# A change to a kernel

A Trainium2 kernel in raw Bass. Each change is traced through the code before it is run; then its result is given, and at the end why.

## The inputs

From the reference program:

~~~python
kernel_name = 'mk_flamingo_gated_d4_seqx_r8_8bc4fb'
~~~

The reference program's inputs, by name, type and shape:

~~~text
x: float32 [16, 128, 256]
ctx_2048: float32 [16, 128, 256]
g_xattn: float32 [4]
g_ffn: float32 [4]
L0_xattn_ssm_kernel: float32 [16, 256]
L0_xattn_D: float32 [16]
L0_ffn_router_w: float32 [64, 256]
L0_ffn_gate_up_proj: float32 [64, 128, 256]
L0_ffn_down_proj: float32 [64, 256, 64]
L0_ffn_shared_gate_w: float32 [64, 256]
L0_ffn_shared_up_w: float32 [64, 256]
L0_ffn_shared_down_w: float32 [256, 64]
L0_ffn_shared_expert_gate_w: float32 [1, 256]
L1_xattn_Wq: float32 [256, 256]
L1_xattn_Wk: float32 [256, 256]
L1_xattn_Wv: float32 [256, 256]
L1_ffn_router_w: float32 [256, 8]
L1_ffn_w1: float32 [8, 256, 1024]
L1_ffn_w2: float32 [8, 512, 256]
L1_ffn_w_gate: float32 [256, 1024]
L1_ffn_w_up: float32 [256, 1024]
L1_ffn_w_down: float32 [1024, 256]
L2_xattn_Wq: float32 [256, 256]
L2_xattn_bq: float32 [256]
L2_xattn_Wkv: float32 [256, 512]
L2_xattn_bkv: float32 [512]
L2_xattn_Wp: float32 [256, 256]
L2_xattn_bp: float32 [256]
L2_ffn_W1: float32 [1024, 256]
L2_ffn_b1: float32 [1024]
L2_ffn_W2: float32 [256, 1024]
L2_ffn_b2: float32 [256]
L2_ffn_s_act1: float32 [1]
L2_ffn_s_act2: float32 [1]
L3_ffn_w1: float32 [1024, 256]
L3_ffn_w2: float32 [256, 1024]
~~~

## The kernel

This version passes the check below. Parts that the changes do not touch are left out, as marked.

~~~python
from contextlib import ExitStack, contextmanager
import numpy as np
import concourse.bass as bass
from concourse import mybir
F32 = mybir.dt.float32
F16 = mybir.dt.float16
BF16 = mybir.dt.bfloat16
ALU = mybir.AluOpType
ACT = mybir.ActivationFunctionType
AXX = mybir.AxisListType.X
P = 128
NB = 16
D = 256
KT = D // P
T = NB * P
# ... lines 16 to 19 left out
    sh = Shared()
    def sb(n, shape, dt=F32):
        return ctx.enter_context(nc.sbuf_tensor(n, shape, dt))
    sh.X = sb("X", [P, NB, D])
    sh.H = sb("H", [P, NB, D])
    sh.gates = sb("gates", [P, 8])
    graw = sb("graw", [P, 8])
    sh.eps = sb("eps", [P, 1])
    sh.ident = sb("ident", [P, P])
    sh.ident16 = sb("ident16", [P, P], BF16)
    sh.identh = sb("identh", [P, P], F16)
# ... lines 31 to 50 left out
    sh.graw = graw
# ... lines 52 to 56 left out
class Layernorm:
    def __init__(self, nc, ctx, sh, name):
        self.nc, self.sh = nc, sh
# ... lines 60 to 63 left out
        self.std = ctx.enter_context(nc.sbuf_tensor(name + "_std", [P, NB], F32))
        self.rstd = ctx.enter_context(nc.sbuf_tensor(name + "_rstd", [P, NB], F32))
# ... lines 66 to 81 left out
    def pair(self, dve, p):
# ... lines 83 to 92 left out
    def whole(self, eng):
        eng.wait_ge(self.s_norm, NB)
def long_convolution(nc, sh, x, ctx_flip, ctxT_flip, ssm_pad, ssm_D):
    NH, HD = 16, 8
    W = D + P
    HG = 2
    NG = NH // HG
    NP = NG // 2
    CG = 32 // HD
    R = 3 * HD
    Q = 4
    NS, NA = 3, 6
# ... lines 105 to 108 left out
    with ExitStack() as ctx:
        def sb(n, shape, dt=F32):
            return ctx.enter_context(nc.sbuf_tensor("conv_" + n, shape, dt))
# ... lines 112 to 118 left out
        parts = sb("parts", [P, 4, NB, D], F16)
# ... lines 120 to 129 left out
        rows = nc.dram_tensor("conv_rows", [4, NB, P, D], F16, kind="Internal").ap()
        gate = sh.gates[:, 0:1]
        S = ctx.enter_context(nc.psum_tensor("conv_S", [P, NS, HG, 512], F32))
# ... lines 133 to 145 left out
        with nc.Block() as block:
            @block.sync
            def _(sp):
                def first(c):
# ... lines 150 to 182 left out
            def _(act):
# ... lines 184 to 190 left out
                def queries(c):
                    act.wait_ge(s_shift, c + 1)
                    for t in range(c * Q, c * Q + Q):
                        nc.scalar.activation(sh.H[:, t, :], sh.X[:, t, :], ACT.Identity, bias=shift[:, t:t + 1],
                                             scale=rstd[:, t:t + 1]).then_inc(s_norm, 1)
                    act.wait_ge(s_norm, c * Q + Q)
                    nc.scalar.activation(parts[:, 0, quarter(c), :], sh.H[:, quarter(c), :], ACT.Copy).then_inc(s_qhi, 1)
                def values(b):
                    if b % Q == 0:
                        act.wait_ge(s_vt[b // Q], 16)
                    if b >= 2:
                        act.wait_ge(s_Y, (b - 1) * NP)
                    for mt in range(KT):
                        flat = vpad[:, b % 2, mt, :, :].rearrange("p h c -> p (h c)")
                        dst = bass.AP(flat.tensor, flat.offset, [flat.ap[0], [P + HD, NH], [1, HD]])
                        nc.scalar.activation(dst, vt[:, b, mt, :].rearrange("p (h j) -> p h j", j=HD), ACT.Copy).then_inc(s_vpad, 1)
# ... lines 207 to 254 left out
            def _(dve):
# ... lines 256 to 277 left out
                def output(b):
                    dve.wait_ge(s_Y, (b + 1) * NP)
                    nc.vector.scalar_tensor_tensor(out=sh.X[:, b, :], in0=Y[:, b % 2, 0:D], scalar=gate,
                                                   in1=sh.X[:, b, :], op0=ALU.mult, op1=ALU.add).then_inc(s_res, 1)
# ... lines 282 to 310 left out
            def _(pe):
                def scores(k):
# ... lines 313 to 324 left out
                def values(q):
                    b, p = divmod(q, NP)
                    if p == 0:
                        pe.wait_ge(s_vpad, 2 * b + 2)
                        if b >= 2:
                            pe.wait_ge(s_res, b - 1)
                    for k in (2 * q, 2 * q + 1):
                        pe.wait_ge(s_Ap if by_pool[k] else s_Ad, counted(k))
                    for mt in range(KT):
                        for cg in range(4):
                            k, h = 2 * q + cg % 2, cg * CG + p
                            at = slice(cg * 32, cg * 32 + 32)
                            a = A[:, k % NA, cg // 2, :]
                            last = nc.tensor.matmul(Y[at, b % 2, mt * P:D], vpad[:, b % 2, mt, h, at], a[:, mt * D:D + mt * P],
                                                    start=mt == 0 and p == 0, stop=mt == 1 and p == NP - 1, skip_group_check=True)
                    last.then_inc(s_Y, 1)
# ... lines 341 to 349 left out
class Transposed:
    PAIRS = NB // 2
    def __init__(self, nc, ctx, sh, name, norm=None):
        self.nc, self.sh, self.norm = nc, sh, norm
        self.s_hi, self.s_lo, self.s_T, self.s_even, self.s_odd = (
            nc.alloc_semaphore(name=f"{name}_{n}") for n in ("hi", "lo", "T", "even", "odd"))
        self.parts = ctx.enter_context(nc.sbuf_tensor(name + "_parts", [P, 2, 2, 2, D], F16))
# ... lines 357 to 366 left out
    def target(self, p, par):
# ... lines 368 to 371 left out
        nc, sh = self.nc, self.sh
# ... lines 373 to 388 left out
        nc, sh = self.nc, self.sh
# ... lines 390 to 420 left out
    def whole(self, eng):
        eng.wait_ge(self.s_even, self.PAIRS + 2)
        eng.wait_ge(self.s_odd, self.PAIRS + 2)
class NormTransposed:
# ... lines 425 to 427 left out
    BANKS = 4
    def __init__(self, nc, ctx, sh, name):
        self.nc, self.sh = nc, sh
# ... lines 431 to 434 left out
        self.std, self.rstd, self.shift = (ctx.enter_context(nc.sbuf_tensor(f"{name}_{x}", [P, NB], F32)) for x in ("std", "rstd", "shift"))
# ... lines 436 to 438 left out
    def target(self, part, p):
# ... lines 440 to 443 left out
        nc, sh = self.nc, self.sh
# ... lines 445 to 470 left out
    def scalar(self, act):
        nc, sh = self.nc, self.sh
# ... lines 473 to 476 left out
        def normalise(c):
            act.wait_ge(self.s_shift, c + 1)
            for t in range(c * self.Q, (c + 1) * self.Q):
                nc.scalar.activation(sh.H[:, t, :], sh.X[:, t, :], ACT.Identity, bias=self.shift[:, t:t + 1],
                                     scale=self.rstd[:, t:t + 1]).then_inc(self.s_norm, 1)
# ... lines 482 to 510 left out
    def whole(self, eng):
        eng.wait_ge(self.s_lo, self.PAIRS)
# ... lines 513 to 533 left out
        self.experts, self.top, self.tiles, self.rows, self.chunk = experts, top, tiles, rows, chunk
# ... lines 535 to 537 left out
class ExpertWeights:
    FIRST = 3
    def __init__(self, nc, ctx, sh, m, w, name):
        self.nc, self.sh, self.m, self.w = nc, sh, m, w
# ... lines 542 to 544 left out
        sh.W = ctx.enter_context(nc.sbuf_tensor(name, [P, m.tiles + 2 * m.chunk, 2, TW], F16))
# ... lines 546 to 548 left out
    def parts(self, i, part):
# ... lines 550 to 573 left out
def route(nc, sh, m, hT, load, router, weights_T, name):
# ... lines 575 to 577 left out
    with ExitStack() as ctx:
        def sb(n, shape, dt=F32):
            return ctx.enter_context(nc.sbuf_tensor(f"{name}_{n}", shape, dt))
# ... lines 581 to 587 left out
        chosen = sb("chosen", [P, NB, 8])
# ... lines 589 to 681 left out
def experts(nc, sh, m, load, weights_T, gate, name):
    CT = 512
# ... lines 684 to 686 left out
    with ExitStack() as ctx:
        def sb(n, shape, dt=F32):
            return ctx.enter_context(nc.sbuf_tensor(f"{name}_{n}", shape, dt))
# ... lines 690 to 699 left out
        O = ctx.enter_context(nc.psum_tensor(name + "_O", [P, CT // P, D], F32))
        s_wb, s_G, s_U, s_sg, s_t1, s_a, s_hi, s_lo, s_O = map(sems2, ("wb", "G", "U", "sg", "t1", "a", "hi", "lo", "O"))
        s_res = nc.alloc_semaphore(name=name + "_res")
# ... lines 703 to 721 left out
        with nc.Block() as block:
            @block.sync
            def _(sp):
                def step(c, f, u, n):
# ... lines 726 to 732 left out
            def _(act):
                def step(f, u, n, split=None):
# ... lines 735 to 750 left out
            def _(dve):
                def step(f, u, n, split=None):
# ... lines 753 to 771 left out
                def output(c):
                    u = (NF - 1) % 2
                    dve.wait_ge(s_O[u], (c + 1) * uses[u] + 1)
                    xs = sh.X[:, bass.ds(c * (CT // P), CT // P), :]
                    nc.vector.scalar_tensor_tensor(out=xs, in0=O[:, :, :], scalar=gate, in1=xs, op0=ALU.mult,
                                                   op1=ALU.add).then_inc(s_res, 1)
# ... lines 778 to 847 left out
def rms_attention(nc, sh, ctxT, weights, gate, clear):
    NH, HD = 32, 8
    SLOT = 32
    GH = P // SLOT
    NG = NH // GH
    HALF = NG // 2
# ... lines 854 to 857 left out
    RING = 3
    with ExitStack() as ctx:
        def sb(n, shape, dt=F32, where=ctx):
            return where.enter_context(nc.sbuf_tensor("rms_" + n, shape, dt))
# ... lines 862 to 868 left out
        nothing = sb("nothing", [P, clear.shape[1]], F16)
# ... lines 870 to 884 left out
        with ExitStack() as inner:
# ... lines 886 to 891 left out
            sq = sb("sq", [P, 2, 2 * D], F32, inner)
# ... lines 893 to 928 left out
            with nc.Block() as block:
# ... lines 930 to 956 left out
                def _(act):
# ... lines 958 to 966 left out
                    for t in range(NB):
# ... lines 968 to 976 left out
                        if t % QT == 1 and t > QT:
                            c = t // QT - 1
                            act.wait_ge(s_ss, (c + 1) * QT)
                            nc.scalar.activation(root[:, c * QT:(c + 1) * QT, :], ss[:, c * QT:(c + 1) * QT, :], ACT.Sqrt, bias=eps6[:, 0:1],
                                                 scale=1.0 / HD).then_inc(s_root, 1)
                    act.wait_ge(s_ss, NB)
                    nc.scalar.activation(root[:, NB - QT:NB, :], ss[:, NB - QT:NB, :], ACT.Sqrt, bias=eps6[:, 0:1],
                                         scale=1.0 / HD).then_inc(s_root, 1)
# ... lines 985 to 1014 left out
        qT = sb("qT", [P, 2, NG, P], F16)
        kT = sb("kT", [P, 2, NG, P], F16)
# ... lines 1017 to 1021 left out
        S = ctx.enter_context(nc.psum_tensor("rms_S", [P, 2, 2, HALF, P], F32))
        O = ctx.enter_context(nc.psum_tensor("rms_O", [P, 2, HALF, P], F32))
        B = ctx.enter_context(nc.psum_tensor("rms_B", [P, HALF, GH, SLOT], F32))
        s_TQ, s_TK, s_qT, s_kT, s_S, s_E, s_O, s_oT, s_B, s_inv, s_on, s_res = map(sem, (
            "TQ", "TK", "qT", "kT", "S", "E", "O", "oT", "B", "inv", "on", "res"))
        ROUNDS = NB * NR
        with nc.Block() as block:
# ... lines 1029 to 1036 left out
            def _(pe):
# ... lines 1038 to 1049 left out
                def scores(n):
# ... lines 1051 to 1062 left out
                def values(t, half):
                    if half == 0:
                        pe.wait_ge(s_vx, t + 1)
                    pe.wait_ge(s_E, t * NR + half * 2 + 2)
                    if t:
                        pe.wait_ge(s_oT, 2 * (t - 1) + half + 1)
                    for i in range(HALF):
                        for j in range(GH):
                            at = slice(j * SLOT, (j + 1) * SLOT)
                            last = nc.tensor.matmul(O[at, half, i, :], vx[:, t % 2, (half * HALF + i) * GH + j, :], E[:, half * 2 + j // 2, j % 2, i, :],
                                                    start=True, stop=True, skip_group_check=True)
                    last.then_inc(s_O, 1)
# ... lines 1075 to 1126 left out
            def _(dve):
                def keys(t):
                    dve.wait_ge(s_TK, t + 1)
                    if t >= 2:
                        dve.wait_ge(s_S, (t - 1) * NR)
                    nc.vector.tensor_copy(kT[:, t % 2, :, :], TT[:, :, :]).then_inc(s_kT, 1)
                def evacuate(t, half):
# ... lines 1134 to 1137 left out
                    nc.vector.tensor_copy(oT[:, half, :, :], O[:, half, :, :]).then_inc(s_oT, 1)
                def output(t, half):
                    n = 2 * t + half
                    heads = B[:, :, :, :].rearrange("p i j s -> p (i j) s")
                    dve.wait_ge(s_B, n + 1)
                    nc.vector.reciprocal(inv[:, half, :], heads[:, :, HD]).then_inc(s_inv, 1)
                    dve.wait_ge(s_inv, n + 1)
                    nc.vector.tensor_tensor(on[:, half, :, :], heads[:, :, 0:HD], inv[:, half, :].unsqueeze(2).to_broadcast([P, NH // 2, HD]),
                                            ALU.mult).then_inc(s_on, 1)
                    dve.wait_ge(s_on, n + 1)
                    xs = sh.X[:, t, half * P:(half + 1) * P]
                    nc.vector.scalar_tensor_tensor(out=xs, in0=on[:, half, :, :].rearrange("p h d -> p (h d)"), scalar=gate, in1=xs,
                                                   op0=ALU.mult, op1=ALU.add).then_inc(s_res, 1)
# ... lines 1151 to 1163 left out
def sparse_mixture(nc, sh, w, router, xs_rows, ys_rows, gate, name):
    NE, NT, NS = 8, 40, 8
    CT = 512
# ... lines 1167 to 1169 left out
    EARLY = 4
    with ExitStack() as ctx:
        def sb(n, shape, dt=F32):
            return ctx.enter_context(nc.sbuf_tensor(f"{name}_{n}", shape, dt))
# ... lines 1174 to 1176 left out
        parts = sh.H[:, :, :].rearrange("p t d -> p (t d)").bitcast(F16).rearrange("p (t a d) -> p t a d", t=NB, a=2)
# ... lines 1178 to 1186 left out
        chosen = sb("chosen", [P, NB, 8])
# ... lines 1188 to 1198 left out
        before = sb("before", [P, NE, NE])
# ... lines 1200 to 1212 left out
        O = ctx.enter_context(nc.psum_tensor(name + "_O", [P, 4, D], F32))
# ... lines 1214 to 1233 left out
        def splits(i):
            first = EARLY + (3 * i if i < 4 else 12 + 2 * (i - 4))
# ... lines 1236 to 1240 left out
        with nc.Block() as block:
# ... lines 1242 to 1260 left out
            def _(pool):
# ... lines 1262 to 1271 left out
                for t in range(NB):
                    for j in range(2):
                        nc.gpsimd.indirect_dma_start(
                            out=xs_rows, out_offset=bass.IndirectOffsetOnAxis(ap=slot[:, j, t:t + 1], axis=0),
                            in_=parts[:, t, :, :].rearrange("p a d -> p (a d)"), in_offset=None).then_inc(s_sc, 16)
# ... lines 1277 to 1287 left out
            def _(act):
                act.wait_ge(s_mv, NB)
                nc.scalar.activation(std[:, :], mv[:, :, 1], ACT.Sqrt, bias=sh.eps[:, 0:1]).then_inc(s_std, 1)
                act.wait_ge(s_rw, 16)
                nc.scalar.activation(rwp[:, 0, :, :], rw[:, :, :], ACT.Copy).then_inc(s_rhi, 1)
                def high(t):
                    act.wait_ge(s_norm, t + 1)
                    nc.scalar.activation(parts[:, t, 0, :], Hs[:, t // 2 % 2, t % 2, :], ACT.Copy).then_inc(s_hi, 1)
# ... lines 1296 to 1312 left out
                def evacuate(s):
# ... lines 1314 to 1316 left out
                    nc.scalar.activation(ys[:, s % 2, :, :], O[:, s % 2 * 2:s % 2 * 2 + 2, :], ACT.Copy).then_inc(s_y, 1)
# ... lines 1318 to 1331 left out
            def _(dve):
# ... lines 1333 to 1343 left out
                def normalise(p):
# ... lines 1345 to 1347 left out
                    for t in (2 * p, 2 * p + 1):
                        dve.wait_ge(s_hi, t + 1)
                        nc.vector.tensor_tensor(parts[:, t, 1, :], Hs[:, p % 2, t % 2, :], parts[:, t, 0, :], ALU.subtract).then_inc(s_lo, 1)
# ... lines 1351 to 1411 left out
                def output(c):
                    x = sh.X[:, 4 * c:4 * c + 4, :]
                    nc.vector.scalar_tensor_tensor(out=x, in0=O[:, :, :], scalar=gate, in1=x, op0=ALU.mult, op1=ALU.add).then_inc(s_res, 1)
                    dve.wait_ge(s_res, c + 1)
# ... lines 1416 to 1454 left out
            def _(pe):
# ... lines 1456 to 1492 left out
                def up_slots(i, out, base, first):
                    s, pair = slots(i)
# ... lines 1495 to 1536 left out
                def down_slots(i):
                    s, pair = slots(i)
# ... lines 1539 to 1571 left out
        self.nc, self.sh, self.ints, self.ready = nc, sh, ints, ready
# ... lines 1573 to 1591 left out
class QuantisedWeights:
# ... lines 1593 to 1595 left out
        def sb(n, shape, dt=F32):
            return ctx.enter_context(nc.sbuf_tensor("qf_" + n, shape, dt))
# ... lines 1598 to 1606 left out
        def sb(n, shape, dt=F32):
            return ctx.enter_context(nc.sbuf_tensor("qf_" + n, shape, dt))
# ... lines 1609 to 1621 left out
    def greatest(self, pool):
# ... lines 1623 to 1661 left out
def quantised_attention(nc, sh, a, gate, next_weights, next_gate):
    NH, HD = 16, 16
    SLOT = 2 * HD
    GH = P // SLOT
    NG = NH // GH
    LN255 = float(np.log(255.0))
    with ExitStack() as ctx:
        def sb(n, shape, dt=F32, where=ctx):
            return where.enter_context(nc.sbuf_tensor("qa_" + n, shape, dt))
        def sem(n):
            return nc.alloc_semaphore(name="qa_" + n)
        qT = sb("qT", [P, NG, T], F16)
        kT = sb("kT", [P, NG, T], F16)
        V = sb("V", [P, NB, D], BF16)
        sq = sb("sq", [P, NB, NH])
        wp = sb("wp", [P, 2, KT * D], F16)
        Q, PAIRS = 4, NB // 2
        with ExitStack() as inner:
# ... lines 1680 to 1683 left out
            rows = sb("rows", [1, 2, D], F32, inner)
# ... lines 1685 to 1714 left out
            def target(part, p):
# ... lines 1716 to 1727 left out
            with nc.Block() as block:
                @block.sync
                def _(sp):
# ... lines 1731 to 1733 left out
                    sp.dma_start(rows[:, 0, :], a["qa_bq"].partition_broadcast(1)).then_inc(s_b, 16)
                    sp.dma_start(rows[:, 1, :], a["qa_bk"].partition_broadcast(1)).then_inc(s_b, 16)
# ... lines 1736 to 1744 left out
                def _(pool):
# ... lines 1746 to 1748 left out
                    def weights_low(parts, source, hi, lo):
                        pool.wait_ge(hi, 1)
                        nc.gpsimd.tensor_tensor(parts[:, 1, :], source[:, :], parts[:, 0, :], ALU.subtract).then_inc(lo, 1)
# ... lines 1752 to 1760 left out
                    nc.gpsimd.tensor_copy(rows16[:, 0, :, :], rows[:, :, :]).then_inc(s_rhi, 1)
                    pool.wait_ge(s_rhi, 1)
                    nc.gpsimd.tensor_tensor(rows16[:, 1, :, :], rows[:, :, :], rows16[:, 0, :, :], ALU.subtract).then_inc(s_rlo, 1)
# ... lines 1764 to 1778 left out
                def _(pe):
                    def project(p, which, parts, w, done):
                        for i in range(2):
                            t = 2 * p + i
                            out = QP[:, p % 2, i, :]
                            for part in range(2):
                                nc.tensor.matmul(out, ones[0:1, :], rows16[0:1, part, which, :], start=part == 0, stop=False, skip_group_check=True)
                            n = 0
                            for xp, wp_ in PRODUCTS:
                                for k in range(KT):
                                    last = nc.tensor.matmul(out, parts[:, xp, k, t * P:(t + 1) * P], w[:, wp_, k * D:(k + 1) * D],
# ... lines 1790 to 1802 left out
                    def values(n):
                        m, c = divmod(n, Q)
                        if n >= 2:
                            pe.wait_ge(s_evv, n - 1)
                        i = 0
                        for wpart, xpart in PRODUCTS:
                            for k in range(KT):
                                last = nc.tensor.matmul(VP[:, n % 2, :], wv[:, wpart, k * D + m * P:k * D + (m + 1) * P], cT[:, xpart, k, columns(c)],
                                                        start=i == 0, stop=i == 5)
                                i += 1
                        last.then_inc(s_mmv, 1)
                    def rows_turned(p):
# ... lines 1815 to 1817 left out
                        for i in range(2):
                            for k in range(KT):
                                last = nc.tensor.transpose(HT[:, p % 2, k, i, :], sh.H[:, 2 * p + i, k * P:(k + 1) * P], sh.ident[:, :])
# ... lines 1821 to 1852 left out
                    for p in range(PAIRS):
                        values(p)
# ... lines 1855 to 1868 left out
                def _(act):
                    def weights_high(parts, source, ready, n, hi):
                        act.wait_ge(ready, n)
                        nc.scalar.activation(parts[:, 0, :], source[:, :], ACT.Copy).then_inc(hi, 1)
# ... lines 1873 to 1875 left out
                    def deviations(c):
                        act.wait_ge(s_mv, (c + 1) * Q)
                        nc.scalar.activation(std[:, quarter(c)], mv[:, quarter(c), 1], ACT.Sqrt, bias=sh.eps[:, 0:1]).then_inc(s_std, 1)
                    def normalise(t):
                        act.wait_ge(s_shift, t // Q + 1)
                        nc.scalar.activation(sh.H[:, t, :], sh.X[:, t, :], ACT.Identity, bias=shift[:, t:t + 1], scale=rstd[:, t:t + 1]).then_inc(s_norm, 1)
                    def value_columns(n):
                        m, c = divmod(n, Q)
                        act.wait_ge(s_mmv, n + 1)
                        nc.scalar.activation(vT[:, m, columns(c)], VP[:, n % 2, :], ACT.Identity, bias=bv[:, m:m + 1]).then_inc(s_evv, 1)
                    def high(p):
                        act.wait_ge(s_T, p + 1)
                        nc.scalar.activation(target(0, p), turned(p), ACT.Copy).then_inc(s_hi, 1)
                    pairs = kT[:, :, :].rearrange("p g (b c r) -> p g b c r", c=P, r=2)
# ... lines 1890 to 1898 left out
                    def queries_turned(p):
                        act.wait_ge(s_Tq, p + 1)
                        nc.scalar.activation(qT[:, :, 2 * p * P:(2 * p + 2) * P].rearrange("p g (i q) -> p i g q", i=2),
# ... lines 1902 to 1926 left out
                def _(dve):
# ... lines 1928 to 1940 left out
                    def low(p):
                        dve.wait_ge(s_hi, p + 1)
                        nc.vector.tensor_tensor(target(1, p), turned(p), target(0, p), ALU.subtract).then_inc(s_lo, 1)
# ... lines 1944 to 1960 left out
                    def queries(p):
# ... lines 1962 to 1964 left out
                        divided(p, sq, rq, 4e-8, s_evq)
# ... lines 1966 to 2000 left out
                    low(5)
                    next_weights.integers(dve, 0)
                    next_weights.hidden_bias(dve)
                    low(6)
                    next_weights.output_bias(dve)
                    low(7)
                    value_integers()
                    for m in range(KT):
                        nc.vector.tensor_scalar(wpf[:, m * D:(m + 1) * D], wpf[:, m * D:(m + 1) * D], sv[:, m:m + 1], None, ALU.mult).then_inc(s_wps, 1)
                    for p in range(PAIRS):
                        queries(p)
                        if p == 3:
                            next_weights.divided(dve, 1)
                        if p == 4:
                            next_weights.rounded(dve, 1)
                        if p == 5:
                            next_weights.integers(dve, 1)
                    dve.wait_ge(s_wphi, 1)
                    nc.vector.tensor_tensor(wp[:, 1, :], wpf[:, :], wp[:, 0, :], ALU.subtract)
# ... lines 2020 to 2029 stand in the diff
        U8, U16 = mybir.dt.uint8, mybir.dt.uint16
        e8 = sb("e8", [P, RING, T], U8)
        eT = sb("eT", [P, RING, NB // 2, P], U16)
# ... lines 2033 to 2044 stand in the diff
                    for u in range(units):
                        sp.wait_ge(s_E, u + 1)
                        if u >= RING:
                            sp.wait_ge(s_cast, u - RING + 1)
                        sp.dma_start_transpose(eT[:, u % RING, :, :], e8[:, u % RING, :].bitcast(U16)).then_inc(s_X[u % RING], 16)
                @block.gpsimd
                def _(pool):
                    for u in range(units):
                        pool.wait_ge(s_X[u % RING], 16 * (u // RING + 1))
                        if u >= RING:
                            pool.wait_ge(s_V, u - RING + 1)
                        pairs = eT[:, u % RING, :, :].rearrange("p b q -> p (b q)").bitcast(U8).rearrange("p (b q r) -> p b r q", q=P, r=2)
# ... lines 2057 to 2074 stand in the diff
                        if h == 0 and t >= 2:
                            pe.wait_ge(s_o, t - 1)
                        for b in range(NB):
# ... lines 2078 to 2098 stand in the diff
                            if u >= RING:
                                act.wait_ge(s_X[u % RING], 16 * (u // RING))
                            nc.scalar.activation(e8[:, u % RING, :], scores[:, u % RING, :], ACT.Exp, bias=nb[:, p % 2, i:i + 1],
                                                 accum_out=sums[:, u:u + 1]).then_inc(s_E, 1)
                            if u % NH == LAG - 1 and u >= NH:
                                output(u // NH - 1)
# ... lines 2105 to 2121 stand in the diff
    with ExitStack() as ctx:
        def sb(n, shape, dt=F32):
            return ctx.enter_context(nc.sbuf_tensor("qa_" + n, shape, dt))
        def sem(n):
            return nc.alloc_semaphore(name="qa_out_" + n)
        inv = sb("inv", [P, NB, heads])
        TP = ctx.enter_context(nc.psum_tensor("qa_oT_TP", [P, 3, KT, 2, P], F32))
        Q = ctx.enter_context(nc.psum_tensor("qa_out", [P, 3, 2, D], F32))
        s_inv, s_scaled, s_T, s_hi, s_lo, s_mm, s_res = map(sem, ("inv", "scaled", "T", "hi", "lo", "mm", "res"))
        def target(part, p):
            return sh.hT[:, part, :, 2 * p * P:(2 * p + 2) * P]
        def turned(p):
            return TP[:, p % 3, :, :, :].rearrange("p k i q -> p k (i q)")
        with nc.Block() as block:
            @block.gpsimd
            def _(pool):
                pool.wait_ge(s_inv, 1)
                for t in range(NB):
                    h = sh.H[:, t, :].rearrange("p (h d) -> p h d", h=heads)
                    nc.gpsimd.tensor_tensor(h, h, inv[:, t, :].unsqueeze(2).to_broadcast([P, heads, D // heads]), ALU.mult).then_inc(s_scaled, 1)
            @block.scalar
            def _(act):
                for p in range(PAIRS):
                    act.wait_ge(s_T, p + 1)
                    nc.scalar.activation(target(0, p), turned(p), ACT.Copy).then_inc(s_hi, 1)
            @block.vector
            def _(dve):
                def low(p):
                    dve.wait_ge(s_hi, p + 1)
                    nc.vector.tensor_tensor(target(1, p), turned(p), target(0, p), ALU.subtract).then_inc(s_lo, 1)
# ... lines 2152 to 2163 left out
            def _(pe):
                def transposes(p):
# ... lines 2166 to 2168 left out
                    for i in range(2):
                        for k in range(KT):
                            last = nc.tensor.transpose(TP[:, p % 3, k, i, :], sh.H[:, 2 * p + i, k * P:(k + 1) * P], sh.ident[:, :])
# ... lines 2172 to 2197 left out
def quantised_ffn(nc, sh, weights):
# ... lines 2199 to 2201 left out
    CT = Q * P
    RING = 3
    w1, w2, b1, b2, c = weights.w1, weights.w2, weights.b1, weights.b2, weights.c
    with ExitStack() as ctx:
        def sb(n, shape, dt=F32):
            return ctx.enter_context(nc.sbuf_tensor("qf_" + n, shape, dt))
# ... lines 2208 to 2211 left out
        std, rstd, scale, shift = (sb(x, [P, NB]) for x in ("std", "rstd", "scale", "shift"))
# ... lines 2213 to 2218 left out
        Hp = ctx.enter_context(nc.psum_tensor("qf_H", [P, RING, CT], F32))
        TI = ctx.enter_context(nc.psum_tensor("qf_TI", [P, KT, Q, P], F16))
        O = ctx.enter_context(nc.psum_tensor("qf_O", [P, 2, Q, D], F32))
        (s_ones, s_stats, s_mv, s_std, s_rstd, s_scale, s_shift, s_norm, s_Z, s_ints, s_TI, s_hT, s_H, s_r, s_z, s_hq, s_D, s_O, s_res) = map(sem, (
            "ones", "stats", "mv", "std", "rstd", "scale", "shift", "norm", "Z", "ints", "TI", "hT", "H", "r", "z", "hq", "D", "O", "res"))
        def quarter(q):
            return slice(q * Q, (q + 1) * Q)
        with nc.Block() as block:
# ... lines 2227 to 2230 left out
            def _(pe):
# ... lines 2232 to 2239 left out
                def hidden(n):
                    q, f = divmod(n, NF)
# ... lines 2242 to 2248 left out
                def biases(q):
                    if q >= 2:
                        pe.wait_ge(s_res, 2 * (q - 1))
                    for i in range(Q):
                        nc.tensor.matmul(O[:, q % 2, i, :], ones[0:1, :], b2[0:1, :], start=i % 2 == 0, stop=False, skip_group_check=True)
                def down(n):
                    q, f = divmod(n, NF)
                    pe.wait_ge(s_hq, n + 1)
                    for i in range(Q):
                        last = nc.tensor.matmul(O[:, q % 2, i, :], hq[:, n % 4, i * P:(i + 1) * P], w2[:, f * D:(f + 1) * D],
# ... lines 2259 to 2268 left out
                for n in range(NQ * NF):
                    q, f = divmod(n, NF)
# ... lines 2271 to 2278 left out
            def _(act):
                def deviations(q):
                    act.wait_ge(s_mv, (q + 1) * Q)
                    nc.scalar.activation(std[:, quarter(q)], mv[:, quarter(q), 1], ACT.Sqrt, bias=sh.eps[:, 0:1]).then_inc(s_std, 1)
                def normalise(t):
                    act.wait_ge(s_shift, t // Q + 1)
                    nc.scalar.activation(sh.H[:, t, :], sh.X[:, t, :], ACT.Identity, bias=shift[:, t:t + 1], scale=scale[:, t:t + 1]).then_inc(s_norm, 1)
# ... lines 2286 to 2289 left out
                def relu(n):
# ... lines 2291 to 2294 left out
                    nc.scalar.activation(r[:, n % RING, :], Hp[:, n % RING, :], ACT.Relu, bias=b1[:, f:f + 1], scale=c[:, 4:5]).then_inc(s_r, 1)
# ... lines 2296 to 2301 left out
                for n in range(NQ * NF):
                    q, f = divmod(n, NF)
# ... lines 2304 to 2309 left out
            def _(dve):
# ... lines 2311 to 2316 left out
                def scales(q):
# ... lines 2318 to 2320 left out
                    nc.vector.tensor_scalar(scale[:, quarter(q)], rstd[:, quarter(q)], weights.rsa[:, 0:1], None, ALU.mult).then_inc(s_scale, 1)
                    dve.wait_ge(s_scale, q + 1)
                    nc.vector.scalar_tensor_tensor(out=shift[:, quarter(q)], in0=mv[:, quarter(q), 0], scalar=-1.0, in1=scale[:, quarter(q)],
                                                   op0=ALU.mult, op1=ALU.mult).then_inc(s_shift, 1)
                def integers(q):
                    dve.wait_ge(s_norm, (q + 1) * Q)
                    nc.vector.tensor_scalar(Z[:, q % 2, :, :], sh.H[:, quarter(q), :], MAGIC, MAGIC, ALU.add, ALU.subtract).then_inc(s_Z, 1)
# ... lines 2328 to 2336 left out
                def output(q):
                    dve.wait_ge(s_O, q + 1)
                    for pair in range(2):
                        xs = sh.X[:, q * Q + 2 * pair:q * Q + 2 * pair + 2, :]
                        nc.vector.scalar_tensor_tensor(out=xs, in0=O[:, q % 2, 2 * pair:2 * pair + 2, :], scalar=c[:, 5:6], in1=xs, op0=ALU.mult,
                                                       op1=ALU.add).then_inc(s_res, 1)
# ... lines 2343 to 2351 left out
                for n in range(NQ * NF):
                    q, f = divmod(n, NF)
# ... lines 2354 to 2359 left out
class TernaryWeights:
# ... lines 2361 to 2368 left out
        def sb(n, shape, dt=F32):
            return ctx.enter_context(nc.sbuf_tensor("tf_" + n, shape, dt))
# ... lines 2371 to 2385 left out
    def turn(self, sp):
# ... lines 2387 to 2391 left out
        for f in range(self.NF):
            for part in range(2):
                sp.dma_start_transpose(self.w1[:, part, :, f * P:(f + 1) * P], self.n1[:, part, f, :]).then_inc(self.s_w, 16)
# ... lines 2395 to 2439 left out
def causal_attention(nc, sh, a, gate, next_weights):
    NH, HD = 16, 16
    SLOT = 64
    PARTS = 3 * HD
    NG = NH // 2
    HALF = NG // 2
    CW = 32
    CG = P // CW
# ... lines 2448 to 2450 left out
    with ExitStack() as ctx:
        def sb(n, shape, dt=F32):
            return ctx.enter_context(nc.sbuf_tensor("ca_" + n, shape, dt))
# ... lines 2454 to 2466 left out
        qT = sb("qT", [P, 2, NG, P], F16)
        qT2 = sb("qT2", [P, 2, NG, P], F16)
        kT = sb("kT", [P, 4, NG, P], F16)
# ... lines 2470 to 2478 left out
        O = ctx.enter_context(nc.psum_tensor("ca_O", [P, CG, P], F32))
        B = ctx.enter_context(nc.psum_tensor("ca_B", [P, CG, CG, CW], F32))
        s_cx = [sem(f"cx{c}") for c in range(NB // Q)]
        (s_set, s_mask, s_mask16, s_stats, s_mv, s_std, s_rstd, s_shift, s_norm, s_qhi, s_qlo, s_khi, s_klo, s_vx, s_TQ, s_TK, s_T2, s_qT, s_kT, s_q2,
         s_S1, s_max, s_neg, s_ST, s_E, s_O, s_oT, s_B, s_inv, s_on, s_res) = map(sem, (
# ... lines 2484 to 2488 left out
        with nc.Block() as block:
# ... lines 2490 to 2532 left out
            def _(act):
                def deviations(c):
                    act.wait_ge(s_mv, (c + 1) * Q)
                    nc.scalar.activation(std[:, quarter(c)], mv[:, quarter(c), 1], ACT.Sqrt, bias=sh.eps[:, 0:1]).then_inc(s_std, 1)
                def normalise(t):
                    act.wait_ge(s_shift, t // Q + 1)
                    nc.scalar.activation(sh.H[:, t, :], sh.X[:, t, :], ACT.Identity, bias=shift[:, t:t + 1], scale=rstd[:, t:t + 1]).then_inc(s_norm, 1)
                def queries(t):
# ... lines 2541 to 2543 left out
                    nc.scalar.activation(qT[:, t % 2, :, :], TQ[:, :, :], ACT.Copy).then_inc(s_qT, 1)
# ... lines 2545 to 2549 left out
                def exponentials(t, r):
# ... lines 2551 to 2553 left out
                    nc.scalar.activation(E[:, r, :, :, :], ST[:, :, :, :], ACT.Exp, scale=SCALE).then_inc(s_E, 1)
# ... lines 2555 to 2575 left out
            def _(dve):
# ... lines 2577 to 2595 left out
                def keys(t):
# ... lines 2597 to 2599 left out
                    nc.vector.tensor_copy(kT[:, t % 4, :, :], TQ[:, :, :]).then_inc(s_kT, 1)
                def evacuate(t):
# ... lines 2602 to 2604 left out
                    nc.vector.tensor_copy(oT[:, :, :], O[:, :, :]).then_inc(s_oT, 1)
                def output(t):
                    heads = B[:, :, :, :].rearrange("p b c s -> p (b c) s")
                    dve.wait_ge(s_B, t + 1)
                    nc.vector.reciprocal(inv[:, :], heads[:, :, HD]).then_inc(s_inv, 1)
                    dve.wait_ge(s_inv, t + 1)
                    nc.vector.tensor_tensor(on[:, :, :], heads[:, :, 0:HD], inv[:, :].unsqueeze(2).to_broadcast([P, NH, HD]), ALU.mult).then_inc(s_on, 1)
                    dve.wait_ge(s_on, t + 1)
                    nc.vector.scalar_tensor_tensor(out=sh.X[:, t, :], in0=on[:, :, :].rearrange("p h d -> p (h d)"), scalar=gate,
                                                   in1=sh.X[:, t, :], op0=ALU.mult, op1=ALU.add).then_inc(s_res, 1)
# ... lines 2615 to 2657 left out
            def _(pe):
# ... lines 2659 to 2676 left out
                def masked(out, side, r, rows_used, left, right, done):
                    for j in range(2):
                        nc.tensor.matmul(out[:, j, :, :], sh.ident16[:, :], mask[:, side, :, :], start=True, stop=False, skip_group_check=True)
                    for i in range(HALF):
                        for j in range(2):
                            rows = slice(j * SLOT, j * SLOT + rows_used)
# ... lines 2683 to 2685 left out
                def scores(t, r):
# ... lines 2687 to 2692 left out
                def shifted_scores(t, r):
                    if r == 0:
                        pe.wait_ge(s_q2, t + 1)
                    if 2 * t + r:
                        pe.wait_ge(s_E, 2 * t + r)
                    masked(ST, 1, r, PARTS + 1, kT[:, t % 4, :, :], qT2[:, t % 2, :, :], s_ST)
                def values(t, r):
                    if r == 0:
                        pe.wait_ge(s_vx, t + 1)
                        if t:
                            pe.wait_ge(s_oT, t)
                    pe.wait_ge(s_E, 2 * t + r + 1)
                    for pair in range(2):
                        for c in range(CG):
                            i, j = pair * 2 + c // 2, c % 2
                            h = 2 * (r * HALF + i) + j
                            last = nc.tensor.matmul(O[c * CW:(c + 1) * CW, r * 2 + pair, :], vx[:, t % 4, h, :], E[:, r, j, i, :],
                                                    start=True, stop=True, skip_group_check=True)
                    last.then_inc(s_O, 1)
# ... lines 2712 to 2746 left out
def ternary_ffn(nc, sh, weights, gate, out):
# ... lines 2748 to 2751 left out
    with ExitStack() as ctx:
        def sb(n, shape, dt=F32):
            return ctx.enter_context(nc.sbuf_tensor("tf_" + n, shape, dt))
# ... lines 2755 to 2771 left out
        O = ctx.enter_context(nc.psum_tensor("tf_O", [P, 2, D], F32))
# ... lines 2773 to 2778 left out
        with nc.Block() as block:
# ... lines 2780 to 2839 left out
            def _(act):
                def deviations(c):
                    act.wait_ge(s_mv, (c + 1) * Q)
                    nc.scalar.activation(std[:, quarter(c)], mv[:, quarter(c), 1], ACT.Sqrt, bias=sh.eps[:, 0:1]).then_inc(s_std, 1)
                def normalise(t):
                    act.wait_ge(s_shift, t // Q + 1)
                    nc.scalar.activation(sh.H[:, t, :], sh.X[:, t, :], ACT.Identity, bias=shift[:, t:t + 1], scale=rstd[:, t:t + 1]).then_inc(s_norm, 1)
# ... lines 2847 to 2850 left out
                def gelu(t):
# ... lines 2852 to 2854 left out
                    nc.scalar.activation(g[:, t % 2, :], Hp[:, t % 2, :], ACT.Gelu_apprx_tanh, scale=inv1[:, t:t + 1]).then_inc(s_g, 1)
                def integers(t):
# ... lines 2857 to 2859 left out
                    nc.scalar.activation(gi[:, t % 2, :], z[:, t % 2, :], ACT.Identity, bias=magic[:, 0:1]).then_inc(s_gi, 1)
# ... lines 2861 to 2885 left out
            def _(dve):
# ... lines 2887 to 2907 left out
                def integers(t):
                    nc.vector.tensor_scalar(Z[:, t, :], sh.H[:, t, :], ra[:, t:t + 1], MAGIC, ALU.mult, ALU.add).then_inc(s_Z, 1)
# ... lines 2910 to 2923 left out
                def output(t):
                    dve.wait_ge(s_O, t + 1)
                    dve.wait_ge(s_ga, t + 1)
                    if t >= 2:
                        dve.wait_ge(s_res, t - 1)
                    nc.vector.scalar_tensor_tensor(out=tmp[:, t % 2, :].rearrange("q (m p) -> q m p", m=KT),
                                                   in0=O[:, t % 2, :].rearrange("q (m p) -> q m p", m=KT), scalar=ga2[:, t:t + 1],
                                                   in1=weights.s2b[:, :].rearrange("q (p m) -> q m p", m=KT),
                                                   op0=ALU.mult, op1=ALU.mult).then_inc(s_tmp, 1)
# ... lines 2933 to 2955 left out
    before = nc.snapshot_sems()
# ... lines 2957 to 2961 left out
        sh = make_shared(nc, ctx, a["g_xattn"], a["g_ffn"])
        with own_semaphores(nc):
            long_convolution(nc, sh, a["x"], a["ctx_flip"], a["ctxT_flip"], a["ssm_pad"], a["ssm_D"])
        sh.hT = ctx.enter_context(nc.sbuf_tensor("hT", [P, 2, KT, T], F16))
# ... lines 2966 to 3000 left out
    I = gu.shape[1] // 2
# ... lines 3002 to 3052 left out
~~~

## The check

Each version is built for the chip and then run in the instruction-level simulator with its race detector on. The run must end, and the outputs must be finite and agree with the reference within bounds. A version can fail by a data race, a semaphore race, a deadlock, NaN or inf, wrong values, a read of memory that it has not written, or a refusal by the build. The simulator fills memory that was never written with NaN and refuses most reads of bytes that still belong to an earlier tile.

## Change 1, to the kernel above

~~~diff
--- before.py
+++ after.py
@@ -2020,10 +2020,12 @@
                     scales_ = sq[:, :, :].rearrange("p t h -> p (t h)")
                     nc.vector.tensor_scalar(scales_, scales_, float(HD) ** -0.5, None, ALU.mult)
         units = NB * NH
+        pairs_of_units = units // 2
         RING = 4
         LAG = 8
-        SLOTS, HALVES, HW, QW = 3, 2, 1024, 512
-        mx = sb("mx", [P, RING, HALVES])
+        QW, BANKS = 512, 7
+        mx = sb("mx", [P, RING])
+        first_mx = sb("first_mx", [P, 2])
         nb = sb("nb", [P, 2, 2])
         sums = sb("sums", [P, NB * NH])
         scores = sb("scores", [P, RING, T])
@@ -2033,12 +2035,15 @@
         pT = sb("pT", [P, RING, NB, P], BF16)
         s_S, s_mx, s_nb, s_E, s_cast, s_V, s_o = map(sem, ("S", "mx", "nb", "E", "cast", "V", "o"))
         s_X = [sem(f"X{i}") for i in range(RING)]
-        def part(n):
-            pair, i = divmod(n, 4)
-            return 2 * pair + i % 2, i // 2
+        def first_half(k):
+            return 2 * k + 1, (0, 1), ((4, 6), (0, 6))[k % 2]
+        def whole(k):
+            return 2 * k, (0, 1, 2, 3), ((0, 1, 2, 3), (1, 2, 3, 4))[k % 2]
+        def second_half(k):
+            return 2 * k + 1, (2, 3), ((4, 5), (0, 5))[k % 2]
         with ExitStack() as pctx:
-            S = pctx.enter_context(nc.psum_tensor("qa_S", [P, SLOTS, HW], F32))
-            O = pctx.enter_context(nc.psum_tensor("qa_O", [P, 2, 512], F32))
+            S = pctx.enter_context(nc.psum_tensor("qa_S", [P, BANKS, QW], F32))
+            O = pctx.enter_context(nc.psum_tensor("qa_O", [P, 2, NH * HD], F32))
             with nc.Block() as block:
                 @block.sync
                 def _(sp):
@@ -2057,18 +2062,15 @@
                         nc.gpsimd.tensor_copy(pT[:, u % RING, :, :].rearrange("p (b r) q -> p b r q", r=2), pairs).then_inc(s_cast, 1)
                 @block.tensor
                 def _(pe):
-                    def fill(n):
-                        u, half = part(n)
+                    def quarters(a_pass, chosen):
+                        u, parts, banks = a_pass
                         t, h = divmod(u, NH)
                         g, j = divmod(h, GH)
                         rows = slice(j * SLOT, (j + 1) * SLOT)
-                        if n >= SLOTS:
-                            pe.wait_ge(s_mx, n - SLOTS + 1)
-                        for q in range(HW // QW):
-                            first = half * HW + q * QW
-                            last = nc.tensor.matmul(S[:, n % SLOTS, q * QW:(q + 1) * QW], qT[rows, g, t * P:(t + 1) * P],
-                                                    kT[rows, g, first:first + QW], start=True, stop=True)
-                        last.then_inc(s_S, 1)
+                        for i in chosen:
+                            last = nc.tensor.matmul(S[:, banks[i], :], qT[rows, g, t * P:(t + 1) * P], kT[rows, g, parts[i] * QW:(parts[i] + 1) * QW],
+                                                    start=True, stop=True)
+                        return last
                     def values(u):
                         t, h = divmod(u, NH)
                         pe.wait_ge(s_cast, u + 1)
@@ -2078,21 +2080,38 @@
                             last = nc.tensor.matmul(O[:, t % 2, h * HD:(h + 1) * HD], pT[:, u % RING, b, :],
                                                     V[:, b, h * HD:(h + 1) * HD], start=b == 0, stop=b == NB - 1)
                         last.then_inc(s_V, 1)
-                    for p in range((units + LAG) // 2):
-                        for i in range(2):
-                            if 2 * p < units:
-                                fill(4 * p + 2 * i)
-                                fill(4 * p + 2 * i + 1)
-                            if 2 * p + i >= LAG:
-                                values(2 * p + i - LAG)
+                    def passed(k, step):
+                        if k >= 0:
+                            pe.wait_ge(s_mx, 3 * k + step + 1)
+                    def start_whole(k):
+                        quarters(whole(k), (1, 2, 3) if k % 2 == 0 else (0, 1, 2))
+                    quarters(first_half(0), (0, 1)).then_inc(s_S, 1)
+                    start_whole(0)
+                    for k in range(pairs_of_units):
+                        passed(k - 1, 2)
+                        quarters(whole(k), (0,) if k % 2 == 0 else (3,)).then_inc(s_S, 1)
+                        quarters(second_half(k), (1,))
+                        passed(k, 0)
+                        quarters(second_half(k), (0,)).then_inc(s_S, 1)
+                        if k + 1 < pairs_of_units:
+                            quarters(first_half(k + 1), (1,))
+                        if 2 * k >= LAG:
+                            values(2 * k - LAG)
+                            values(2 * k + 1 - LAG)
+                        if k + 1 < pairs_of_units:
+                            passed(k, 1)
+                            quarters(first_half(k + 1), (0,)).then_inc(s_S, 1)
+                            start_whole(k + 1)
+                    for u in range(units - LAG, units):
+                        values(u)
                 @block.scalar
                 def _(act):
                     def output(t):
                         act.wait_ge(s_V, t * NH + NH)
-                        nc.scalar.activation(sh.H[:, t, :], O[:, t % 2, 0:NH * HD], ACT.Copy).then_inc(s_o, 1)
+                        nc.scalar.activation(sh.H[:, t, :], O[:, t % 2, :], ACT.Copy).then_inc(s_o, 1)
                     for p in range(units // 2):
-                        act.wait_ge(s_mx, 4 * p + 4)
-                        nc.scalar.activation(nb[:, p % 2, :], mx[:, 2 * p % RING:2 * p % RING + 2, 1], ACT.Copy, bias=LN255, scale=-1.0).then_inc(s_nb, 1)
+                        act.wait_ge(s_mx, 3 * p + 3)
+                        nc.scalar.activation(nb[:, p % 2, :], mx[:, 2 * p % RING:2 * p % RING + 2], ACT.Copy, bias=LN255, scale=-1.0).then_inc(s_nb, 1)
                         act.wait_ge(s_nb, p + 1)
                         for i in range(2):
                             u = 2 * p + i
@@ -2105,17 +2124,21 @@
                     output(NB - 1)
                 @block.vector
                 def _(dve):
-                    for n in range(2 * units):
-                        u, half = part(n)
+                    def maximum(a_pass, n, so_far, greatest):
+                        u, parts, banks = a_pass
                         t, h = divmod(u, NH)
                         dve.wait_ge(s_S, n + 1)
-                        if half:
-                            dve.wait_ge(s_mx, n - 1)
-                        elif u >= RING:
-                            dve.wait_ge(s_E, u - RING + 1)
-                        nc.vector.tensor_scalar(scores[:, u % RING, half * HW:(half + 1) * HW], S[:, n % SLOTS, :], sq[:, t, h:h + 1],
-                                                mx[:, u % RING, 0:1] if half else None, ALU.mult, ALU.max,
-                                                accum_out=mx[:, u % RING, half:half + 1]).then_inc(s_mx, 1)
+                        target = scores[:, u % RING, parts[0] * QW:(parts[-1] + 1) * QW].rearrange("p (b c) -> p b c", c=QW)
+                        nc.vector.tensor_scalar(target, S[:, banks[0]:banks[-1] + 1:banks[1] - banks[0], :], sq[:, t, h:h + 1], so_far,
+                                                ALU.mult, ALU.max, accum_out=greatest).then_inc(s_mx, 1)
+                    for k in range(pairs_of_units):
+                        first, a, b = first_mx[:, k % 2:k % 2 + 1], 2 * k % RING, (2 * k + 1) % RING
+                        if 2 * k >= RING:
+                            dve.wait_ge(s_E, 2 * k + 2 - RING)
+                        maximum(first_half(k), 3 * k, None, first)
+                        maximum(whole(k), 3 * k + 1, None, mx[:, a:a + 1])
+                        dve.wait_ge(s_mx, 3 * k + 1)
+                        maximum(second_half(k), 3 * k + 2, first, mx[:, b:b + 1])
         scaled_projection(nc, sh, sums, wp, gate, NH)
 def scaled_projection(nc, sh, sums, wp, gate, heads):
     PAIRS = NB // 2
~~~

### Trace

1. Hunks in order.
 - Hunk 1: `mx` shrinks to `[P, RING]`, `first_mx` `[P, 2]` is new, and `SLOTS, HALVES, HW` become `QW, BANKS = 512, 7`.
 - Hunk 2: `part` is replaced by `first_half`, `whole` and `second_half`. `S` becomes `[P, 7, 512]` and `O` becomes `[P, 2, NH * HD]`.
 - Hunk 3: `fill` is replaced by `quarters`.
 - Hunk 4: PE gets a new order, with three `s_S` increments per pair and waits on `s_mx`. ACT reads `O[:, t % 2, :]` and waits for `3 * p + 3`.
 - Hunk 5: DVE makes three passes per pair, with strided bank reads.

2. PSUM space. `S` is 7 x 512 x 4 = 14336 bytes per partition. `O` is 2 x 256 x 4 = 2048 bytes. Together they make 16384, exactly eight banks. The old sum was 3 x 1024 x 4 + 2 x 512 x 4 = 16384 as well, so it fits. One difference matters later: the old `O` gave each `t % 2` its own bank, while the new one puts both halves into one 2 KiB bank. SBUF goes from 32 bytes to 16 + 8.

3. Are the `S` banks free when PE refills them?
 - Opening: `first_half(0)` fills banks 4 and 6, s_S = 1. `start_whole(0)` fills 1, 2, 3.
 - k = 0: `quarters(whole(0), (0,))` fills bank 0, s_S = 2. `second_half(0)` part (1,) fills bank 5, never used before. `passed(0, 0)` waits s_mx >= 1, so 4 and 6 have been read; bank 4 is filled, s_S = 3, then bank 6 for `first_half(1)`. `passed(0, 1)` waits s_mx >= 2, so banks 0 to 3 are free; bank 0 is filled, s_S = 4, and `start_whole(1)` fills 1, 2, 3.
 - k = 1: `passed(0, 2)` waits s_mx >= 3, freeing 4 and 5. Bank 4 is filled, s_S = 5, then bank 5. `passed(1, 0)` waits 4, freeing 0 and 6; bank 0, s_S = 6, then bank 6. `passed(1, 1)` waits 5, freeing 1 to 4; bank 4, s_S = 7, then 1, 2, 3.
 - k = 2: `passed(1, 2)` waits 6, freeing 0 and 5; bank 0 is filled. The pattern repeats with period two.
 - Last, k = 127: no `first_half(128)` is issued, and s_S ends at 384 = 3 x 128.
 Every refill follows the DVE read of the bank, and the DVE order 3k, 3k+1, 3k+2 matches the order of increments. The Trainium skill's TensorE page says matmuls complete in program order, so an increment on the last matmul covers quarters issued earlier.

4. Operands of `maximum`. The slice `S[:, banks[0]:banks[-1] + 1:banks[1] - banks[0], :]` gives 4:7:2 -> 4, 6; 0:7:6 -> 0, 6; 4:6:1 -> 4, 5; 0:6:5 -> 0, 5; 0:4:1; and 1:5:1. The target is `[P, 2 or 4, 512]` of fp32, which matches. Parts (0, 1), (2, 3) and (0..3) cover 0:1024, 1024:2048 and 0:2048. There is one PSUM tensor input, and the scalars are fp32 `[P, 1]`, or None for the second one in the same form as the removed line used. Elements stay 4 bytes, starts are aligned, and the largest bank step is 6 x 512 = 3072 elements.

5. `first_mx` and `mx`. `first_half(k)` writes `first_mx[:, k % 2]`. `second_half(k)` reads it as a scalar after `dve.wait_ge(s_mx, 3 * k + 1)`, which is reached exactly when that first pass is complete. The same-engine stale scalar hazard is closed by that wait. Overwriting at k + 2 follows `dve.wait_ge(s_E, 2 * k + 2 - RING)`, with k + 2 in place of k: 2k + 2. That needs exponentials of pair k, which need s_mx >= 3k + 3. The `mx` slots and the `scores` ring close by the same wait: at k = 2 it is s_E >= 2, units 0 and 1, whose slots are the ones reused. ACT reads `mx[:, 2 * p % RING:2 * p % RING + 2]`, 0:2 or 2:4, after 3p + 3.

6. Can the waits form a cycle? DVE at k needs exp(2k - 3), which needs transpose 2k - 7, which may need cast 2k - 11 and values 2k - 15. PE has issued values through 2k - 9 by the end of step k - 1. ACT's `output(t)` at unit 16t + 23 (pair 8t + 11) needs values(16t + 15), issued in step k = 8t + 11 after that pair's last scores. No cycle. Loop ends: k = 4 runs values 0 and 1, k = 127 runs 246 and 247, and the tail runs 248 to 255.

7. Who touches the shared `O` bank, and what orders them? PE writes `O[:, t % 2, h * HD:(h + 1) * HD]`. ACT reads `O[:, t % 2, :]` after `act.wait_ge(s_V, t * NH + NH)`. The only return wait is `if h == 0 and t >= 2: pe.wait_ge(s_o, t - 1)`.
 - t = 0: ACT issues `output(0)` after exp of unit 23, once s_V >= 16. PE's values(16), with t = 1, writes `O[:, 1, 0:16]`. Since t = 1 there is no s_o wait; it needs s_cast >= 17 only.
 - t = 2: values(32) waits s_o >= 1, so `output(0)` is done, but `output(1)`, which reads `O[:, 1, :]`, is not covered. In general values of t runs with only `output(t - 2)` finished.
 So the copy of tile t - 1 and the matmuls of tile t are unordered. With the old shape they hit different banks. Now `O[:, 0, :]` is bytes 0 to 1023 and `O[:, 1, :]` bytes 1024 to 2047 of one bank, on all four quadrants.

8. Does another wait order them indirectly? `output(0)` waits for values(15) and follows exp 23 on ACT. Values(16) is issued in step k = 12, after `passed(12, 0)`, s_mx >= 37. That is DVE's first pass of pair 12, needing s_E >= 22, which does not include exp 23 or the copy after it. Later values of t = 1, such as 18 at k = 13, need s_mx >= 40 and s_E >= 24, meaning exp 23 is done; the copy itself signals only `s_o`. Values 24 and above depend on exp 24, queued behind the copy, but values 16 to 23 do not. Eight heads of PE writes can therefore overlap the ACT read, and their timing is close: PE reaches step 12 about when ACT finishes pair 11. The Trainium skill's PSUM page states that a TensorE write and a ScalarE read on one bank and quadrant collide even at disjoint columns.

9. Accumulation bits in `O`. Each head's group opens with `start=b == 0` and finishes before the next. Clearing the bank's bits leaves data in place, so the values stand apart from the collision.

10. Weighing. The `S` rotation, counts, scalars and loop ends close. The open fault is the shared `O` bank, with nothing ordering `output(t - 1)` against the first eight heads of tile t, for t = 1 to 15. The forecast is a PSUM bank conflict reported between the tensor and scalar engines. The doubt left is whether the detector works at bank granularity for disjoint bytes.

Verdict before the run: it fails with a data race (chance of passing: 33 in 100).

### Result

The version failed with a data race.

~~~text
PsumBankConflict: PSUM bank conflict (core 0): PE WRITE(qa_O) and the earlier Activation READ(qa_O) both use PSUM bank 7, partitions 0-31, and nothing orders them: the earlier instruction is Activation instruction #942 and engine PE is only synchronized with Activation instructions through #938.
Prior Instruction I-26483 : ACT Activation wait:S[qa_V]>=16 out=[dt.float32@H_set:[[4096, 128], [1, 256]]] in=[dt.float32@qa_O_set:[[512, 128], [1, 256]], 0, 1, 0] func=ActivationFunctionType.Copy  update:S[qa_o]++1
Current Instruction I-21043 :  PE Matmult wait:S[qa_cast]>=17 out=[dt.float32@qa_O_set+256:[[512, 128], [1, 16]]] in=[dt.bfloat16@qa_V_set:[[4096, 128], [1, 16]], dt.bfloat16@qa_pT_set:[[8192, 128], [1, 128]]] start_tensor_calc=True stop_tensor_calc=False tile_size=(128, 128) tile_position=(0, 0) 
~~~

## Trying a fix

Step 7 found it: the read under `qa_V`>=16 is `output(0)`, #942; the write at `qa_O_set+256` under `qa_cast`>=17 opens values(16). PE knows Activation only through #938. With seven banks in `S`, `O` must share one, so each tile's first head must wait for the preceding copy.

~~~diff
--- before.py
+++ after.py
@@ -2075,6 +2075,6 @@
                         t, h = divmod(u, NH)
                         pe.wait_ge(s_cast, u + 1)
-                        if h == 0 and t >= 2:
-                            pe.wait_ge(s_o, t - 1)
+                        if h == 0 and t:
+                            pe.wait_ge(s_o, t)
                         for b in range(NB):
                             last = nc.tensor.matmul(O[:, t % 2, h * HD:(h + 1) * HD], pT[:, u % RING, b, :],
~~~

Values(16t) now follows `output(t - 1)`, and later heads follow in PE order. The new risk is deadlock. That copy sits behind exp 16t + 7 and needs values through 16t - 1; PE issues those scores and values by step 8t + 3, while the wait stands in step 8t + 4, so no cycle closes. The run passed about twelve pairs of the period-two `S` rotation unreported. Wrong values later remain a small doubt. Chance of passing: 92 in 100.

The patched version passed the check.

The pass confirms the deadlock argument and the cure: `pe.wait_ge(s_o, t)` orders each copy before the next tile's matmuls. It was not run on a chip. The wait stands no earlier than needed, since the first head is one of the unordered ones. Given up is the overlap of `output(t - 1)` with tile t's opening heads; PE's later scores queue behind that wait too. The seven-bank `S` rotation stays and shows no fault.

## Why change 1 failed

The deciding rule is on the Trainium skill's PSUM page, which reports a TensorE write with a ScalarE read on one bank and quadrant colliding even at disjoint columns. In the first kernel each half of `O` filled its own bank, so a wait on tile t - 2 was enough. A chip would be harmed where the two overlap in time: error 1004 and wrong read data.

The trace in hindsight. The trace's forecast was right, and step 7 decided it.

Step 8 is false in "values 16 to 23 do not" and "Eight heads". Values 20 comes at k = 14 behind s_mx >= 43, whose DVE pass needs s_E >= 26, so exponential 25, queued behind the copy on strict-FIFO ACT. Only values 16 to 19, four heads, are unordered. Step 10 repeats it in "the first eight heads of tile t". Step 7's "the matmuls of tile t are unordered" is too wide in the same way: it holds for the first four heads only.

Step 8's "timing is close" is a guess. The failing run settles step 10's doubt: the check works by bank and quadrant and flags disjoint columns. The patched version passed, so the check found no second fault behind the first.

To carry over. When a double-buffered PSUM tensor is shrunk, recount whether its halves still lie in separate 2 KiB banks; if they now share one on the same 32-partition quadrant, one engine's accesses to either half must also be ordered against another engine's accesses to the other half, by a new or wider wait where no existing wait does it.
